# A change to a kernel

A Trainium2 kernel in raw Bass. Each change is traced through the code before it is run; then its result is given, and at the end why.

## The inputs

From the reference program:

~~~python
kernel_name = 'mk_macaron_d1_jaxref_r8_023bc1'
_drawn_inputs = setup_inputs
def setup_inputs(seed: int=0):
    np.random.seed(seed)
    _w = jnp.asarray
    def _L0_attn_setup():
        import jax, jax.numpy as jnp
        import numpy as np
        KEY_DIM = 16
        key = jax.random.key(seed)
        k1, k2, k3, k4, k5 = jax.random.split(key, 5)
        B, N, D, H, KD, VD = (2, 256, 128, 16, 16, 64)
        return {'x': jax.random.normal(k1, (B, N, D), dtype=jnp.float32), 'query_proj': jax.random.normal(k2, (H, KD, D), dtype=jnp.float32) * 0.02, 'key_proj': jax.random.normal(k3, (H, KD, D), dtype=jnp.float32) * 0.02, 'value_proj': jax.random.normal(k4, (H, VD, D), dtype=jnp.float32) * 0.02, 'output_proj': jax.random.normal(k5, (D, H, VD), dtype=jnp.float32) * 0.02}
    _L0_attn_in = _L0_attn_setup()
    def _L0_ffn_setup():
        import jax, jax.numpy as jnp
        import numpy as np
        NS, L, H = (8, 256, 128)
        M, E, K = (512, 8, 2)
        EPS = 1e-09
        key = jax.random.key(seed)
        ks = jax.random.split(key, 5)
        s = 0.02
        return {'x': jax.random.normal(ks[0], (NS, L, H), jnp.float32), 'Wr': jax.random.normal(ks[1], (H, E), jnp.float32) * s, 'br': jnp.zeros((E,), jnp.float32), 'W1': jax.random.normal(ks[2], (E, H, M), jnp.float32) * s, 'b1': jnp.zeros((E, M), jnp.float32), 'W2': jax.random.normal(ks[3], (E, M, H), jnp.float32) * s, 'b2': jnp.zeros((E, H), jnp.float32)}
    _L0_ffn_in = _L0_ffn_setup()
    _d = {'L0_attn_x': _L0_attn_in['x'], 'L0_attn_query_proj': _L0_attn_in['query_proj'], 'L0_attn_key_proj': _L0_attn_in['key_proj'], 'L0_attn_value_proj': _L0_attn_in['value_proj'], 'L0_attn_output_proj': _L0_attn_in['output_proj'], 'L0_ffn_Wr': _L0_ffn_in['Wr'], 'L0_ffn_br': _L0_ffn_in['br'], 'L0_ffn_W1': _L0_ffn_in['W1'], 'L0_ffn_b1': _L0_ffn_in['b1'], 'L0_ffn_W2': _L0_ffn_in['W2'], 'L0_ffn_b2': _L0_ffn_in['b2']}
    _x0 = _d['L0_attn_x']
    _d['L0_attn_x'] = jax.random.normal(jax.random.fold_in(jax.random.key(seed), 1), (2, 1024, 128), dtype=_x0.dtype)
    del _x0
    return _d
def setup_inputs(seed=0):
    import zlib
    import numpy as np
    out = dict(_drawn_inputs(seed))
    spreads = {'L0_ffn_br': (0.0, 0.1), 'L0_ffn_b1': (0.0, 0.469), 'L0_ffn_b2': (0.0, 0.1)}
    factors = {'L0_attn_query_proj': 8.0,
     'L0_attn_key_proj': 8.0,
     'L0_attn_value_proj': 8.0,
     'L0_attn_output_proj': 8.0}
    for name, (base, spread) in spreads.items():
        noise = np.random.default_rng([zlib.crc32(name.encode()), seed]).standard_normal(out[name].shape)
        drawn = base * np.exp(spread * noise) if base else spread * noise
        out[name] = jnp.asarray(drawn.astype(out[name].dtype))
    for name, factor in factors.items():
        out[name] = (out[name] * factor).astype(out[name].dtype)
    return out
~~~

## The kernel

This version passes the check below. Parts that the changes do not touch are left out, as marked.

~~~python
import concourse.bass as bass
from concourse import mybir
from contextlib import ExitStack
F32 = mybir.dt.float32
F32R = mybir.dt.float32r
I32 = mybir.dt.int32
ALU = mybir.AluOpType
ACT = mybir.ActivationFunctionType
AX = mybir.AxisListType
P = 128
D = 128
B, N = 2, 1024
TOK = B * N
NT = TOK // P
GR = TOK // 512
TPG = NT // GR
E, M = 8, 512
MC = M // P
H, KD, VD = 16, 16, 64
MT = N // P
NP = H // 2
PAIRS = B * NP
LN_EPS = 1e-5
EPS = 1e-9
SCALE = float(KD) ** -0.5
C_ID, C_PRI = 0, P
C_W = P + E
ERING, VRING, SLOTS, LEAD = 8, 4, 3, 5
HPB = 2 * NP * MT
SPB = NP * MT
SETS = 4
HT = NT // B
TILES = 2 * HT + E - 1
QT = 4
QUADS = -(-TILES // QT)
STAGE = 2 * TILES
ROW = D + 1
RSB = D + 4
XRING, YRING = 10, 16
BLANK = 4 * N
WITHIN = "a tile's expert is a count of E - 1 comparisons"
SUMS, SUMS_PER = TILES + 7, 2
NORMED = SUMS + 2 * HT // SUMS_PER + 1
FRONT, RANKED, PLACED, SENT = 2, 8, 9, 10
BASE = 16512
def macaron_kernel(nc, x, cst, wqk, wv, wo, wr, br, w1, b1, w2, b2, out):
    ctx = ExitStack()
    with ctx:
        def sem(name):
            return ctx.enter_context(nc.semaphore(name))
        ps = ctx.enter_context(nc.psum_tensor("ps", [P, 8 * 512], F32))
        def bank(b, n=1):
            return ps[:, b * 512:(b + n) * 512]
        class Zone:
            def __init__(self, at):
                self.at = at
            def put(self, name, shape, dt):
                t = nc.alloc_sbuf_tensor_at(name, shape, dt, offset=self.at)
                n = 4
# ... lines 60 to 72 left out
        warm = z.put("warm", [P, 8], F32)
# ... lines 74 to 76 left out
        ones = z.put("ones", [P, P], F32R)
        below = z.put("below", [P, P], F32R)
# ... lines 79 to 107 left out
        V = z.put("V", [P, MT, H * VD], F32)
# ... lines 109 to 130 left out
        e1hi0 = zv.put("e1hi0", [P, E * M], F32R)
# ... lines 132 to 177 left out
        yl = (yl0, yl1, yl2, yl3)
        qkd = nc.dram_tensor("qk_parts", [2, H, KD, 2, TOK], F32, kind="Internal").ap()
        e1hid = nc.dram_tensor("e1_high", [P, E * M], F32, kind="Internal").ap()
        e1lod = nc.dram_tensor("e1_low", [P, E * M], F32, kind="Internal").ap()
        b1d = nc.dram_tensor("b1_rows", [E, M], F32, kind="Internal").ap()
        b2d = nc.dram_tensor("b2_rows", [E, D], F32, kind="Internal").ap()
        slots = [nc.dram_tensor(f"slots{s}", [TILES * P, ROW], F32, kind="Internal").ap() for s in range(SETS)]
        picked = [nc.dram_tensor(f"picked{s}", [2 * N, D], F32, kind="Internal").ap() for s in range(SETS)]
# ... lines 186 to 189 left out
        s_fill, s_pat, s_ids = sem("s_fill"), sem("s_pat"), sem("s_ids")
        s_e1 = [sem(f"s_e1_{i}") for i in range(4)]
        s_e1hi, s_e1lo, s_e1d = sem("s_e1hi"), sem("s_e1lo"), sem("s_e1d")
# ... lines 193 to 199 left out
        s_out = sem("s_out")
        r_back, r_res, r_st, r_mv, r_eps, r_rstd = (sem(n) for n in ("r_back", "r_res", "r_st", "r_mv", "r_eps", "r_rstd"))
        r_xn, r_twin, r_fwd, r_xf = (sem(n) for n in ("r_xn", "r_twin", "r_fwd", "r_xf"))
        r_logit, r_pr, r_sh, r_ex, r_chain = (sem(n) for n in ("r_logit", "r_pr", "r_sh", "r_ex", "r_chain"))
        r_sel, r_rank, r_rk, r_pos, r_te = (sem(n) for n in ("r_sel", "r_rank", "r_rk", "r_pos", "r_te"))
        s_sent = [sem(f"s_sent{s}") for s in range(SETS)]
        s_yl = [sem(f"s_yl{s}") for s in range(SETS)]
        s_sum = [sem(f"s_sum{s}") for s in range(SETS)]
        s_xs = [sem(f"s_xs{u}") for u in range(XRING)]
        s_yd = [sem(f"s_yd{u}") for u in range(YRING)]
        s_xt, s_thi, s_tlo, s_h, s_pre = (sem(n) for n in ("s_xt", "s_thi", "s_tlo", "s_h", "s_pre"))
        s_gel, s_ht, s_hts, s_y, s_ysb = (sem(n) for n in ("s_gel", "s_ht", "s_hts", "s_y", "s_ysb"))
        n_st, n_mv, n_eps, n_rstd, n_xn, n_fwd, n_hi, n_lo = (
# ... lines 213 to 220 left out
        def tile_of(J):
            s, j = divmod(J, TILES)
            q, tt = divmod(j, QT)
            return s, s * QUADS + q, tt
        def quad_size(Q):
            return min(QT, TILES - Q % QUADS * QT)
        def quad_end(Q):
            s, q = divmod(Q, QUADS)
            return s * TILES + q * QT + quad_size(Q)
        def wait_scattered(eng, J):
            for u in range(YRING):
                n = len([k for k in range(J) if k % YRING == u])
                if n:
                    eng.wait_ge(s_yd[u], 16 * n)
        def logit_cols(s):
            return bank((7, 6, 2, 7)[s])[:, 0:HT * E]
        def rank_cols(s):
            return bank((7, 6, 7, 7)[s])[:, HT * E:(2 * HT + 1) * E]
        def forward_bank(s, g):
            return ((4, 5), (0, 1), (2, 3), (7, 7))[s][g]
        def turned_bank(b, g):
            return ((7, 7), (2, 3))[b][g]
        def outproj_bank(b, g):
            return ((4, 5), (6, 7))[b][g]
        def y_cols(J):
            return bank(5 + J % 2)[:, 0:D]
        UNITS = [(what, hg, g) for hg in range(2) for g in range(2) for what in range(2)]
        UPB = len(UNITS)
        VPB = 2 * MT
        ST = 2 * 16
        PAIR_DMAS = 4
        def value_bank(v):
            return (6, 7, 4, 5)[v % 4]
        def value_tile(v):
            t, half = divmod(v % VPB, 2)
            return V[:, t, half * 512:(half + 1) * 512]
        VALUES = ((0,), (1,), (2,), (3,), (4, 5), (6, 7), (8, 9), (10, 11))
        def slot_bank(u):
            return 2 * (u % HPB % SLOTS)
        def first_step(k):
            return k * MT
        def last_step(k):
            return k * MT + MT - 1
        def load_quad(sp, Q):
            s, q = divmod(Q, QUADS)
            if q == 0:
                sp.wait_ge(s_sent[s], 16 * 2 * HT)
            if Q >= XRING:
                wait_scattered(sp, quad_end(Q - XRING))
            n = quad_size(Q)
            sp.dma_start(xs[s // 2][:, Q % XRING, 0:n, 0:ROW],
                         slots[s][q * QT * P:(q * QT + n) * P, :].rearrange("(j p) r -> p j r", p=P)
                         ).then_inc(s_xs[Q % XRING], 16)
        def load_picked(sp, s):
            wait_scattered(sp, (s + 1) * TILES)
            for k in range(2):
                sp.dma_start(yl[s][:, k, :, :], picked[s][k * N:(k + 1) * N, :].rearrange("(t p) d -> p t d", p=P)
                             ).then_inc(s_yl[s], 16)
        def blank_slots(sp, s):
            if s < 2:
                sp.dma_start(slots[s].rearrange("(p j) r -> p (j r)", p=P), blanks[:, :]).then_inc(s_blank[s], 16)
                return
            sp.dma_start(slots[s].rearrange("(j p) r -> p j r", p=P),
                         blank[:, 0:ROW].unsqueeze(1).broadcast_to([P, TILES, ROW])).then_inc(s_blank[s], 16)
        def load_biases(sp, f):
            sp.dma_start(b1bc[:, :], b1d.rearrange("e m -> (e m)").unsqueeze(0).broadcast_to([P, E * M])
                         ).then_inc(s_b1[f], 16)
# ... lines 288 to 347 left out
        def sync_program(sp):
            def load_x(g):
                sp.dma_start(xt[:, g * TPG:(g + 1) * TPG, :], x_v[g]).then_inc(s_x[g], 16)
# ... lines 351 to 374 left out
            sp.dma_start(wo_sb[:, :, :], wo.rearrange("(p hh) v d -> (hh v) p d", hh=2)).then_inc(s_wo, 16)
            sp.dma_start(e1hid, e1hi0[:, :].bitcast(F32)).then_inc(s_e1d, 16)
            sp.dma_start(e1lod, e1lo0[:, :].bitcast(F32)).then_inc(s_e1d, 16)
            for Q in range(QUADS, 2 * QUADS):
# ... lines 379 to 384 left out
            sp.wait_ge(s_vs, B * SPB)
            for Q in range(2 * QUADS, 4 * QUADS):
                load_quad(sp, Q)
                if Q == 3 * QUADS + 3:
                    load_picked(sp, 2)
            for g in range(2):
                sp.wait_ge(s_sum[2], HT + (g + 1) * TPG)
                sp.dma_start(out_v[g], xt[:, g * TPG:(g + 1) * TPG, :]).then_inc(s_out, 16)
            load_picked(sp, 3)
            for g in range(2, 4):
                sp.wait_ge(s_sum[3], HT + (g - 1) * TPG)
                sp.dma_start(out_v[g], xt[:, g * TPG:(g + 1) * TPG, :]).then_inc(s_out, 16)
            sp.wait_ge(s_out, 16 * GR)
        def tensor_program(pe):
            def forward(s, g):
                pe.wait_ge(r_xn, 2 * s + g + 1)
                for t in range(TPG):
                    last = nc.tensor.transpose(bank(forward_bank(s, g))[:, t * P:(t + 1) * P],
                                               xa[s][:, 0, g * TPG + t, 0:D], ident)
                last.then_inc(r_fwd, 1)
            def logits(s):
                pe.wait_ge(r_xf, 2 * s + 2)
                for t in range(HT):
                    last = nc.tensor.matmul(logit_cols(s)[:, t * E:(t + 1) * E], xf2[:, t, :], wr_sb[:, :],
                                            start=True, stop=True)
                last.then_inc(r_logit, 1)
            def rank(s):
                pe.wait_ge(r_sel, s + 1)
                nc.tensor.matmul(rank_cols(s), below[:, :], sel[:, s % 2, :], start=True, stop=False)
                for j in range(1, HT + 1):
                    last = nc.tensor.matmul(rank_cols(s)[:, j * E:], ones[:, :], sel[:, s % 2, 0:(HT + 1 - j) * E],
                                            start=False, stop=(j == HT))
                last.then_inc(r_rank, 1)
            def turned(b, g):
                pe.wait_ge(n_xn, 2 * b + g + 1)
                for t in range(TPG):
                    last = nc.tensor.transpose(bank(turned_bank(b, g))[:, t * P:(t + 1) * P], xn[:, g * TPG + t, :], ident)
                last.then_inc(n_fwd, 1)
            expert = {}
            def turn(Q):
                f = Q // (2 * QUADS)
                pe.wait_ge(s_xs[Q % XRING], 16 * (Q // XRING + 1))
                if Q:
                    pe.wait_ge(s_tlo, Q)
                for tt in range(quad_size(Q)):
                    last = nc.tensor.transpose(bank(4)[:, tt * P:(tt + 1) * P], xs[f][:, Q % XRING, tt, 0:D], ident)
                last.then_inc(s_xt, 1)
# ... lines 432 to 468 left out
                                            start=(mc == 0), stop=(mc == MC - 1))
                last.then_inc(s_y, 1)
            def beside(J):
                f, j = divmod(J, STAGE)
                if f == 0:
                    for g in range(2):
                        if j == NORMED + 4 + g:
                            if g:
                                pe.wait_ge(n_lo, 1)
                            turned(0, g)
                else:
                    for g in range(2):
                        if j == FRONT + g:
                            if g:
                                pe.wait_ge(r_xf, 2 * 3 + 1)
                            forward(3, g)
                    if j == FRONT + 3:
                        logits(3)
                    if j == RANKED:
                        rank(3)
            def stage(f):
                first = f * STAGE
                if f:
                    pe.wait_ge(s_e1b, 32)
                else:
                    pe.wait_ge(s_e1lo, 4)
                turn(f * 2 * QUADS)
                for J in range(first, first + STAGE + 2):
                    if J < first + STAGE:
                        s, Q, tt = tile_of(J)
                        hidden(J)
                        if tt == 1 and Q + 1 < 2 * (f + 1) * QUADS:
                            turn(Q + 1)
                        beside(J)
                    if first + 1 <= J <= first + STAGE:
                        middle(J - 1)
                    if J == first + 2:
                        pe.wait_ge(s_e2[f], 16)
                    if J >= first + 2:
                        output(J - 2)
# ... lines 509 to 531 left out
            def scores(b, heads):
                heads = [u for u in heads if u < (b + 1) * HPB]
                for half in range(2):
                    for u in heads:
                        t, x = divmod(u, 2)
                        k, m = divmod(t, MT)
                        if half == 0 and m == 0 and x == 0:
                            pe.wait_ge(s_pair[k % 2], 16 * PAIR_DMAS * (k // 2 + 1))
                        if half == 0 and u - b * HPB >= SLOTS:
                            pe.wait_ge(s_max, u - SLOTS + 1)
                        rows = slice(x * 64, (x + 1) * 64)
                        last = nc.tensor.matmul(bank(slot_bank(u) + half), ks[rows, k % 2, m * P:(m + 1) * P],
                                                qs[rows, k % 2, half * 512:(half + 1) * 512], start=True, stop=True)
                        if half == 1:
                            last.then_inc(s_s, 1)
# ... lines 547 to 557 left out
            def loop(b):
                first = b * SPB
                for t in range(first, first + SPB):
                    scores(b, [2 * t + LEAD, 2 * t + LEAD + 1])
                    if b == 0 and t == first + SPB - 1:
                        pe.wait_ge(s_max, HPB)
                        for g in range(2):
                            turned(1, g)
                    products(t, 0)
                    if b and t == first:
                        pe.wait_ge(r_rk, 3)
                    products(t, 1)
            def outproj(b, g):
                if g == 0:
                    pe.wait_ge(s_o[0], NP * (b + 1))
                    pe.wait_ge(s_o[1], NP * (b + 1))
                for tt in range(TPG):
                    j = g * TPG + tt
                    for p in range(NP):
                        last = nc.tensor.matmul(bank(outproj_bank(b, g))[:, tt * D:(tt + 1) * D],
                                                oT[:, p, j * P:(j + 1) * P], wo_sb[:, p, :],
                                                start=(p == 0), stop=(p == NP - 1))
                last.then_inc(r_back, 1)
            pe.wait_ge(s_id, 16)
            forward(0, 0)
            forward(0, 1)
            pe.wait_ge(s_wr, 16)
            logits(0)
            pe.wait_ge(s_pat, 2)
            pe.wait_ge(s_ids, 1)
            rank(0)
            forward(1, 0)
            forward(1, 1)
            logits(1)
            rank(1)
            stage(0)
            pe.wait_ge(s_wlo, 2)
            pe.wait_ge(s_ysb, STAGE)
            pe.wait_ge(r_rk, 2)
            for u in range(UPB):
                queries(u)
                for v in VALUES[u]:
# ... lines 600 to 642 left out
            pe.wait_ge(s_vd, VPB)
            scores(1, [HPB + 2])
            rank(2)
            scores(1, [HPB + 3, HPB + 4])
            loop(1)
            pe.wait_ge(s_max, 2 * HPB)
            for g in range(2):
                outproj(1, g)
            pe.wait_ge(r_res, 4)
            stage(1)
        def scalar_program(act):
            def forward(s, g):
                act.wait_ge(r_fwd, 2 * s + g + 1)
                if s and g == 0:
                    act.wait_ge(r_logit, s)
                nc.scalar.activation(xf2[:, g * TPG:(g + 1) * TPG, :],
                                     bank(forward_bank(s, g)).rearrange("p (t d) -> p t d", d=P), ACT.Copy).then_inc(r_xf, 1)
            def twin(s, g):
                act.wait_ge(r_xn, 2 * s + g + 1)
                at = slice(g * TPG, (g + 1) * TPG)
                nc.scalar.activation(xa[s][:, 1, at, 0:D], xa[s][:, 0, at, 0:D], ACT.Copy).then_inc(r_twin, 1)
            def exponents(s):
                act.wait_ge(r_sh, s + 1)
                nc.scalar.activation(sex[:, s % 2, :, :], spr[:, s % 2, :, :], ACT.Exp).then_inc(r_ex, 1)
            def turned(b, g):
                act.wait_ge(n_fwd, 2 * b + g + 1)
                nc.scalar.activation(xhi[:, g * 512:(g + 1) * 512], bank(turned_bank(b, g)), ACT.Copy).then_inc(n_hi, 1)
            def high(Q):
                f = Q // (2 * QUADS)
                act.wait_ge(s_xt, Q + 1)
                if Q >= 2:
                    act.wait_ge(s_h, quad_end(Q - 2))
                n = quad_size(Q) * P
                nc.scalar.activation(thi[f][:, Q % 2, 0:n], bank(4)[:, 0:n], ACT.Copy).then_inc(s_thi, 1)
# ... lines 677 to 682 left out
            def copied(J):
                f = J // STAGE
                act.wait_ge(s_ht, J + 1)
                if J >= 2:
                    act.wait_ge(s_y, J - 1)
                nc.scalar.activation(hts[f][:, J % 2, :], bank(2 + J % 2), ACT.Copy).then_inc(s_hts, 1)
            def beside(J):
                f, j = divmod(J, STAGE)
                if f == 0:
                    if j == 6:
                        act.wait_ge(s_wqk, 16)
                        nc.scalar.activation(wqkhi[:, :], wqkraw[:, :], ACT.Copy).then_inc(s_whi, 1)
                    if j == 8:
                        act.wait_ge(s_wv, 16)
                        nc.scalar.activation(wvhi[:, :], wvraw[:, :], ACT.Copy).then_inc(s_whi, 1)
                    for g in range(2):
                        if j == NORMED + 4 + g:
                            turned(0, g)
                else:
                    for g in range(2):
                        if j == FRONT + g:
                            forward(3, g)
                        if j == FRONT + 3 + g:
                            twin(3, g)
                    if j == RANKED + 1:
                        exponents(3)
            def stage(f):
                first = f * STAGE
                high(f * 2 * QUADS)
                for J in range(first, first + STAGE + 1):
                    if J < first + STAGE:
                        s, Q, tt = tile_of(J)
                        if tt == 1 and Q + 1 < 2 * (f + 1) * QUADS:
                            high(Q + 1)
                        beside(J)
                    if J >= first + 1:
                        copied(J - 1)
                    if J < first + STAGE:
                        gelu(J)
# ... lines 722 to 738 left out
            def loop(b, done):
                first = b * HPB
                for u in range(first + done, first + HPB):
                    exps(u)
                    for k in range(b * NP, (b + 1) * NP - 1):
                        if u == 2 * last_step(k) + 5:
                            second_half(k)
                if b == 0:
                    for g in range(2):
                        turned(1, g)
                second_half((b + 1) * NP - 1)
# ... lines 750 to 786 left out
            exps(HPB)
            exps(HPB + 1)
            exponents(2)
            loop(1, 2)
            nc.scalar.activation(warm[:, 3:4], mhalf[:, 0:1], ACT.Gelu)
            stage(1)
        def vector_program(dve):
            def residual(s, g):
                b = s % 2
                dve.wait_ge(r_back, 2 * (s - 2) + g + 1)
                at = (2 * b + g) * TPG
                xg = xt[:, at:at + TPG, :]
                nc.vector.tensor_tensor(xg, xg, bank(outproj_bank(b, g)).rearrange("p (t d) -> p t d", d=D),
                                        ALU.add).then_inc(r_res, 1)
                dve.wait_ge(r_res, 2 * (s - 2) + g + 1)
            def statistics(at, done_st, done_mv, count):
                for t in range(at, at + TPG):
                    last = nc.vector.bn_stats(stats[:, t, :], xt[:, t, :])
                last.then_inc(done_st, 1)
                dve.wait_ge(done_st, count)
                for t in range(at, at + TPG):
                    last = nc.vector.bn_aggr(mv[:, t, :], stats[:, t, :])
                last.then_inc(done_mv, 1)
            def route_statistics(s, g):
                statistics((2 * (s % 2) + g) * TPG, r_st, r_mv, 2 * s + g + 1)
            def scaled(s, g):
                dve.wait_ge(r_rstd, 2 * s + g + 1)
                if s == 3 and g == 0:
                    dve.wait_ge(s_sent[2], 16 * 2 * HT)
                for t in range(TPG):
                    a = (2 * (s % 2) + g) * TPG + t
                    last = nc.vector.tensor_scalar(xa[s][:, 0, g * TPG + t, 0:D], xt[:, a, :], mv[:, a, 0:1], rstd[:, a:a + 1],
                                                   ALU.subtract, ALU.mult)
                last.then_inc(r_xn, 1)
            chained = [0]
            def link(ins):
                chained[0] += 1
                return ins.then_inc(r_chain, 1)
            def linked():
                dve.wait_ge(r_chain, chained[0])
            def over(t):
                return t.unsqueeze(2).broadcast_to([P, HT, E])
            def twice(t):
                return t.unsqueeze(1).broadcast_to([P, 2, HT, E])
            def route_pick(s):
                u = s % 2
                prio = priority.unsqueeze(1).broadcast_to([P, HT, E])
                pr, gw, rest, pick = spr[:, u, :, :], sgw[:, u, :, :], srest[:, u, :, :], spick[:, u, :, :, :]
                col = [scol[:, u, i, :] for i in range(6)]
                dve.wait_ge(r_logit, s + 1)
                nc.vector.tensor_tensor(pr, logit_cols(s).rearrange("p (t e) -> p t e", e=E),
                                        br_sb[:, :].unsqueeze(1).broadcast_to([P, HT, E]), ALU.add).then_inc(r_pr, 1)
                dve.wait_ge(r_pr, s + 1)
                link(nc.vector.tensor_reduce(col[0], pr, AX.X, ALU.max))
                linked()
                nc.vector.tensor_tensor(pr, pr, over(col[0]), ALU.subtract).then_inc(r_sh, 1)
                dve.wait_ge(r_sh, s + 1)
                link(nc.vector.scalar_tensor_tensor(gw, pr, 0.0, prio, ALU.is_equal, ALU.mult))
                linked()
                link(nc.vector.tensor_reduce(col[1], gw, AX.X, ALU.max))
                linked()
                link(nc.vector.tensor_tensor(pick[:, 0, :, :], gw, over(col[1]), ALU.is_equal))
                linked()
                link(nc.vector.scalar_tensor_tensor(rest, pick[:, 0, :, :], -3.0e38, pr, ALU.mult, ALU.add))
                linked()
                link(nc.vector.tensor_reduce(col[0], rest, AX.X, ALU.max))
                linked()
                link(nc.vector.tensor_tensor(gw, rest, over(col[0]), ALU.is_equal))
                linked()
                link(nc.vector.tensor_tensor(gw, gw, prio, ALU.mult))
                linked()
                link(nc.vector.tensor_reduce(col[1], gw, AX.X, ALU.max))
                linked()
                link(nc.vector.tensor_tensor(pick[:, 1, :, :], gw, over(col[1]), ALU.is_equal))
                linked()
                nc.vector.tensor_tensor(sel[:, u, 0:HT * E].rearrange("p (t e) -> p t e", e=E), pick[:, 0, :, :],
                                        pick[:, 1, :, :], ALU.add).then_inc(r_sel, 1)
            def rank_copy(s):
                dve.wait_ge(r_rank, s + 1)
                nc.vector.tensor_copy(srk[:, s % 2, :], rank_cols(s)).then_inc(r_rk, 1)
            def route_place(s):
                u = s % 2
                gw, pick, prod = sgw[:, u, :, :], spick[:, u, :, :, :], sprod[:, u, :, :, :]
                rk, num, base = srk[:, u, :], snum[:, u, :], sbase[:, u, :]
                dve.wait_ge(r_rk, s + 1)
                link(nc.vector.tensor_tensor(scmp[:, u, :, :], rk[:, HT * E:].unsqueeze(2).broadcast_to([P, E, HT]),
                                             full[:, :].unsqueeze(1).broadcast_to([P, E, HT]), ALU.is_gt))
                linked()
                link(nc.vector.tensor_reduce(num[:, 1:E + 1], scmp[:, u, :, :], AX.X, ALU.add))
                linked()
                link(nc.vector.tensor_tensor_scan(base, ones[:, 0:E].bitcast(F32), num[:, 0:E], 0.0, ALU.mult, ALU.add))
                linked()
                link(nc.vector.scalar_tensor_tensor(gw, base.unsqueeze(1).broadcast_to([P, HT, E]), float(P),
                                                    rk[:, 0:HT * E].rearrange("p (t e) -> p t e", e=E), ALU.mult, ALU.add))
                linked()
                link(nc.vector.tensor_tensor(prod, pick, twice(gw), ALU.mult))
                linked()
                with nc.allow_low_precision(reason="whole numbers below 2 ** 13"):
                    nc.vector.tensor_reduce(spos[:, u, :, :], prod, AX.X, ALU.add).then_inc(r_pos, 1)
                link(nc.vector.tensor_tensor(stcmp[:, :, :], base[:, 1:E].unsqueeze(1).broadcast_to([P, QT * QUADS, E - 1]),
                                             steps[:, :].unsqueeze(2).broadcast_to([P, QT * QUADS, E - 1]), ALU.is_le))
                linked()
                with nc.allow_low_precision(reason="whole numbers below 2 ** 13"):
                    nc.vector.tensor_reduce(ste[:, u, :], stcmp[:, :, :], AX.X, ALU.add).then_inc(r_te, 1)
            def route_gate(s):
                u = s % 2
                ex, pick, prod, val = sex[:, u, :, :], spick[:, u, :, :, :], sprod[:, u, :, :, :], sval[:, u, :, :]
                col = [scol[:, u, i, :] for i in range(6)]
                dve.wait_ge(r_ex, s + 1)
                dve.wait_ge(r_pos, s + 1)
                link(nc.vector.tensor_reduce(col[2], ex, AX.X, ALU.add))
                link(nc.vector.tensor_tensor(prod, pick, twice(ex), ALU.mult))
                linked()
                link(nc.vector.tensor_reduce(val, prod, AX.X, ALU.add))
                linked()
                link(nc.vector.tensor_tensor(col[3], val[:, 0, :], val[:, 1, :], ALU.add))
                for into in (4, 5):
                    linked()
                    link(nc.vector.scalar_tensor_tensor(col[into], col[2 * into - 6], EPS, col[3], ALU.mult, ALU.add))
                linked()
                link(nc.vector.reciprocal(col[4], col[5]))
                linked()
                nc.vector.scalar_tensor_tensor(sgate[:, u, :, :], val, 0.5, col[4].unsqueeze(1).broadcast_to([P, 2, HT]),
                                               ALU.mult, ALU.mult).then_inc(r_gate, 1)
            def sums(s, i):
                k, t = divmod(i, HT)
                a = s % 2 * HT + t
                if i == 0:
                    dve.wait_ge(s_yl[s], 32)
                    dve.wait_ge(r_gate, s + 1)
                if k:
                    dve.wait_ge(s_sum[s], t + 1)
                nc.vector.scalar_tensor_tensor(xt[:, a, :], yl[s][:, k, t, :], sgate[:, s % 2, k, t:t + 1], xt[:, a, :],
                                               ALU.mult, ALU.add).then_inc(s_sum[s], 1)
            def norm_statistics(b, g):
                if g == 0:
                    dve.wait_ge(s_sum[b], 2 * HT)
                statistics((2 * b + g) * TPG, n_st, n_mv, 2 * b + g + 1)
            def norm_scaled(b, g):
                dve.wait_ge(n_rstd, 2 * b + g + 1)
                for t in range(TPG):
                    a = (2 * b + g) * TPG + t
                    last = nc.vector.tensor_scalar(xn[:, g * TPG + t, :], xt[:, a, :], mv[:, a, 0:1], rstd[:, a:a + 1],
                                                   ALU.subtract, ALU.mult)
                last.then_inc(n_xn, 1)
            def norm_low(b, g):
                cols = slice(g * 512, (g + 1) * 512)
                dve.wait_ge(n_hi, 2 * b + g + 1)
                nc.vector.tensor_tensor(xlo[:, cols], bank(turned_bank(b, g)), xhi[:, cols].bitcast(F32),
                                        ALU.subtract).then_inc(n_lo, 1)
            expert = {}
            def low(Q):
                f = Q // (2 * QUADS)
                dve.wait_ge(s_thi, Q + 1)
                n = quad_size(Q) * P
                nc.vector.tensor_tensor(tlo[f][:, Q % 2, 0:n], bank(4)[:, 0:n], thi[f][:, Q % 2, 0:n].bitcast(F32),
                                        ALU.subtract).then_inc(s_tlo, 1)
# ... lines 944 to 968 left out
            def beside(J):
                f, j = divmod(J, STAGE)
                s = 2 * f
                if f == 0:
# ... lines 973 to 977 left out
                        nc.vector.tensor_tensor(wvlo[:, :], wvraw[:, :], wvhi[:, :].bitcast(F32), ALU.subtract).then_inc(s_wlo, 1)
                    for g in range(2):
                        if j == NORMED + g:
                            norm_statistics(0, g)
                        if j == NORMED + 3 + g:
                            norm_scaled(0, g)
                        if j == NORMED + 4 + g:
                            norm_low(0, g)
                else:
                    if j == FRONT + 4:
                        route_pick(3)
                    if j == RANKED:
                        rank_copy(3)
                    if j == PLACED:
                        route_place(3)
                    if j == PLACED + 3:
                        route_gate(3)
                if SUMS <= j < SUMS + 2 * HT // SUMS_PER:
                    for i in range(SUMS_PER):
                        sums(s, SUMS_PER * (j - SUMS) + i)
            def stage(f):
                first = f * STAGE
                low(f * 2 * QUADS)
                for J in range(first, first + STAGE + 2):
                    if J < first + STAGE:
                        s, Q, tt = tile_of(J)
                        biased(J)
                        if tt == 1 and Q + 1 < 2 * (f + 1) * QUADS:
                            low(Q + 1)
                    if J >= first + 2:
                        result(J - 2)
                    if J < first + STAGE:
                        beside(J)
# ... lines 1011 to 1017 left out
            def maxima(u):
                c = u % ERING
                dve.wait_ge(s_s, u + 1)
                if u >= ERING:
                    dve.wait_ge(s_av[1], (u - ERING) // 2 + 1)
                nc.vector.tensor_scalar(ef[:, c, :], bank(slot_bank(u), 2), -1.0, None, ALU.mult, ALU.min,
                                        accum_out=nmax[:, c:c + 1]).then_inc(s_max, 1)
# ... lines 1025 to 1031 left out
            def loop(b, done):
                first = b * HPB
                for u in range(first + done, first + HPB):
                    maxima(u)
                    if u % 2 == 1 and u - first >= 3:
                        inverses((u - 3) // 2)
                    for k in range(b * NP, (b + 1) * NP - 1):
                        if u == 2 * last_step(k) + 5:
                            first_half(k)
                    if b == 0 and u == NORM_HEAD:
                        for g in range(2):
                            norm_statistics(1, g)
                    if b and u - first == 8:
                        route_place(2)
                    if b and u - first == 14:
                        route_gate(2)
                inverses((b + 1) * SPB - 1)
                if b == 0:
                    for g in range(2):
                        norm_low(1, g)
                first_half((b + 1) * NP - 1)
# ... lines 1053 to 1107 left out
            route_pick(2)
            values(VPB + 15)
            maxima(HPB + 1)
            maxima(HPB + 2)
            rank_copy(2)
            loop(1, 3)
            for g in range(2):
                residual(3, g)
                route_statistics(3, g)
            scaled(3, 0)
            scaled(3, 1)
            stage(1)
            for i in range(2 * HT):
                sums(3, i)
        def pool_program(pool):
            def patterns():
                nc.gpsimd.memset(ones[:, :].bitcast(F32), 1.0)
                nc.gpsimd.memset(blank[:, :], 0.0).then_inc(s_pat, 1)
                nc.gpsimd.iota(home[:, :, :], [[N, 2], [P, HT]], base=0, channel_multiplier=1)
                nc.gpsimd.iota(steps_i[:, :], [[1, QT * QUADS]], base=0, channel_multiplier=0)
                nc.gpsimd.iota(full_i[:, :], [[P, HT]], base=0, channel_multiplier=0).then_inc(s_iota, 1)
                pool.wait_ge(s_pat, 1)
                nc.gpsimd.memset(blank[:, D:D + 1].bitcast(I32), BLANK)
                pool.wait_ge(s_zero, 1)
                nc.gpsimd.memset(blanks[:, :].rearrange("p (j r) -> p j r", r=ROW)[:, :, D].bitcast(I32), BLANK)
                nc.gpsimd.affine_select(below[:, :], ones[:, :], [[1, P]], ALU.is_gt, 0.0, base=0,
                                        channel_multiplier=-1).then_inc(s_pat, 1)
            def numbers():
                pool.wait_ge(s_iota, 1)
                nc.gpsimd.tensor_copy(steps[:, :], steps_i[:, :])
                nc.gpsimd.tensor_copy(full[:, :], full_i[:, :])
# ... lines 1139 to 1149 left out
            def route_inverse(s, g):
                inverse((2 * (s % 2) + g) * TPG, r_mv, r_eps, r_rstd, 2 * s + g + 1)
            def norm_inverse(b, g):
                inverse((2 * b + g) * TPG, n_mv, n_eps, n_rstd, 2 * b + g + 1)
            def norm_scaled(b, g):
                pool.wait_ge(n_rstd, 2 * b + g + 1)
                for t in range(TPG):
                    a = (2 * b + g) * TPG + t
                    last = nc.gpsimd.tensor_scalar(xn[:, g * TPG + t, :], xt[:, a, :], mv[:, a, 0:1], rstd[:, a:a + 1],
                                                   ALU.subtract, ALU.mult)
                last.then_inc(n_xn, 1)
            def send(s, i):
                k, t = divmod(i, HT)
                if i == 0:
                    pool.wait_ge(s_blank[s], 16)
                    pool.wait_ge(r_pos, s + 1)
                    pool.wait_ge(r_xn, 2 * s + 2)
                if k == 1 and t == 0:
                    pool.wait_ge(r_twin, 2 * s + 2)
                nc.gpsimd.indirect_dma_start(slots[s], bass.IndirectOffsetOnAxis(spos[:, s % 2, k, t:t + 1], 0),
                                             xa[s][:, k, t, 0:ROW], None, bounds_check=TILES * P - 1,
                                             oob_is_err=False).then_inc(s_sent[s], 16)
            def scatter(J):
                s, Q, tt = tile_of(J)
                f = s // 2
                pool.wait_ge(s_ysb, J + 1)
                nc.gpsimd.indirect_dma_start(picked[s],
                                             bass.IndirectOffsetOnAxis(xs[f][:, Q % XRING, tt, D:D + 1].bitcast(I32), 0),
                                             ysb[f][:, J % YRING, :], None, bounds_check=2 * N - 1,
                                             oob_is_err=False).then_inc(s_yd[J % YRING], 16)
            def sums(s, i):
                k, t = divmod(i, HT)
                a = s % 2 * HT + t
                if i == 0:
                    pool.wait_ge(s_yl[s], 32)
                    pool.wait_ge(r_gate, s + 1)
                y = yl[s][:, k, t, :]
                nc.gpsimd.tensor_scalar(y, y, sgate[:, s % 2, k, t:t + 1], None, ALU.mult).then_inc(s_gated, 1)
                pool.wait_ge(s_gated, i + 1)
                if k:
                    pool.wait_ge(s_sum[s], t + 1)
                nc.gpsimd.tensor_tensor(xt[:, a, :], xt[:, a, :], y, ALU.add).then_inc(s_sum[s], 1)
            def scaled_values(t):
                k, m = divmod(t, MT)
                p = k % NP
                r = 2 * (t % VRING)
                pool.wait_ge(s_rs, t + 1)
                if t >= VRING:
                    pool.wait_ge(s_av[1], t - VRING + 1)
                nc.gpsimd.tensor_tensor(vs[:, t % VRING, :].rearrange("q (h v) -> q h v", h=2),
                                        V[:, m, p * 2 * VD:(p + 1) * 2 * VD].rearrange("q (h v) -> q h v", h=2),
                                        rsum[:, r:r + 2].unsqueeze(2).broadcast_to([P, 2, VD]),
                                        ALU.mult).then_inc(s_vs, 1)
            nc.gpsimd.memset(mhalf[:, :], -0.5).then_inc(s_fill, 1)
            patterns()
            pool.wait_ge(s_fill, 1)
            for g in range(2):
                route_inverse(0, g)
            for g in range(2):
                route_inverse(1, g)
            numbers()
            for s in range(2):
                for i in range(2 * HT):
                    send(s, i)
            for J in range(STAGE):
                if J == NORMED:
                    norm_inverse(0, 0)
                if J == NORMED + 1:
                    norm_inverse(0, 1)
                scatter(J)
            for t in range(SPB):
# ... lines 1221 to 1236 left out
            for j in range(SENT):
                scatter(STAGE + j)
            for i in range(2 * HT):
                send(3, i)
            for j in range(SENT, STAGE):
                scatter(STAGE + j)
        s_zero = sem("s_zero")
        r_gate, s_gated, s_iota = sem("r_gate"), sem("s_gated"), sem("s_iota")
        SUM_STEP, SEND_STEP = 6, 10
        NORM_HEAD, NORM_STEP = 2 * (SUM_STEP + 2 * HT) + 4, SUM_STEP + 2 * HT + 6
        block = ctx.enter_context(nc.Block())
        @block.sync
        def _(sp):
            sync_program(sp)
        @block.gpsimd
        def _(pool):
            pool_program(pool)
        @block.scalar
        def _(act):
            scalar_program(act)
        @block.vector
        def _(dve):
            vector_program(dve)
        @block.tensor
        def _(pe):
            tensor_program(pe)
def kernel(L0_attn_x, L0_attn_query_proj, L0_attn_key_proj, L0_attn_value_proj, L0_attn_output_proj,
# ... lines 1264 to 1287 left out
    for name, a in arrays.items():
        a = np.ascontiguousarray(a)
        feed[f"in_{name}"] = a
        args.append(nc.dram_tensor(f"in_{name}", a.shape, F32, kind="ExternalInput").ap())
    args.append(nc.dram_tensor("out_0", (B, N, D), F32, kind="ExternalOutput").ap())
# ... lines 1293 to 1295 left out
~~~

## The check

Each version is built for the chip and then run in the instruction-level simulator with its race detector on. The run must end, and the outputs must be finite and agree with the reference within bounds. A version can fail by a data race, a semaphore race, a deadlock, NaN or inf, wrong values, a read of memory that it has not written, or a refusal by the build. The simulator fills memory that was never written with NaN and refuses most reads of bytes that still belong to an earlier tile.

## Change 1, to the kernel above

~~~diff
--- before.py
+++ after.py
@@ -39,9 +39,10 @@
 XRING, YRING = 10, 16
 BLANK = 4 * N
 WITHIN = "a tile's expert is a count of E - 1 comparisons"
-SUMS, SUMS_PER = TILES + 7, 2
-NORMED = SUMS + 2 * HT // SUMS_PER + 1
-FRONT, RANKED, PLACED, SENT = 2, 8, 9, 10
+SUMS, SUMS_PER = (TILES + 5, TILES + 9), 2
+NORMED = SUMS[0] + 2 * HT // SUMS_PER + 1
+LOGITS, PICKED, RANKED, PLACED, SENT = 2, 3, 5, 6, 4
+WARM = (30, 14, 20)
 BASE = 16512
 def macaron_kernel(nc, x, cst, wqk, wv, wo, wr, br, w1, b1, w2, b2, out):
     ctx = ExitStack()
@@ -203,7 +204,7 @@
         r_logit, r_pr, r_sh, r_ex, r_chain = (sem(n) for n in ("r_logit", "r_pr", "r_sh", "r_ex", "r_chain"))
         r_sel, r_rank, r_rk, r_pos, r_te = (sem(n) for n in ("r_sel", "r_rank", "r_rk", "r_pos", "r_te"))
         s_sent = [sem(f"s_sent{s}") for s in range(SETS)]
-        s_yl = [sem(f"s_yl{s}") for s in range(SETS)]
+        s_yl = [[sem(f"s_yl{s}_{g}") for g in range(2)] for s in range(SETS)]
         s_sum = [sem(f"s_sum{s}") for s in range(SETS)]
         s_xs = [sem(f"s_xs{u}") for u in range(XRING)]
         s_yd = [sem(f"s_yd{u}") for u in range(YRING)]
@@ -242,6 +243,10 @@
             return ((7, 7), (2, 3))[b][g]
         def outproj_bank(b, g):
             return ((4, 5), (6, 7))[b][g]
+        def sum_of(i):
+            g, r = divmod(i, 2 * TPG)
+            k, t = divmod(r, TPG)
+            return g, k, g * TPG + t
         def y_cols(J):
             return bank(5 + J % 2)[:, 0:D]
         UNITS = [(what, hg, g) for hg in range(2) for g in range(2) for what in range(2)]
@@ -273,9 +278,11 @@
                          ).then_inc(s_xs[Q % XRING], 16)
         def load_picked(sp, s):
             wait_scattered(sp, (s + 1) * TILES)
-            for k in range(2):
-                sp.dma_start(yl[s][:, k, :, :], picked[s][k * N:(k + 1) * N, :].rearrange("(t p) d -> p t d", p=P)
-                             ).then_inc(s_yl[s], 16)
+            for g in range(2):
+                for k in range(2):
+                    at = k * N + g * 512
+                    sp.dma_start(yl[s][:, k, g * TPG:(g + 1) * TPG, :],
+                                 picked[s][at:at + 512, :].rearrange("(t p) d -> p t d", p=P)).then_inc(s_yl[s][g], 16)
         def blank_slots(sp, s):
             if s < 2:
                 sp.dma_start(slots[s].rearrange("(p j) r -> p (j r)", p=P), blanks[:, :]).then_inc(s_blank[s], 16)
@@ -388,11 +395,11 @@
                 if Q == 3 * QUADS + 3:
                     load_picked(sp, 2)
             for g in range(2):
-                sp.wait_ge(s_sum[2], HT + (g + 1) * TPG)
+                sp.wait_ge(s_sum[2], (g + 1) * 2 * TPG)
                 sp.dma_start(out_v[g], xt[:, g * TPG:(g + 1) * TPG, :]).then_inc(s_out, 16)
             load_picked(sp, 3)
             for g in range(2, 4):
-                sp.wait_ge(s_sum[3], HT + (g - 1) * TPG)
+                sp.wait_ge(s_sum[3], (g - 1) * 2 * TPG)
                 sp.dma_start(out_v[g], xt[:, g * TPG:(g + 1) * TPG, :]).then_inc(s_out, 16)
             sp.wait_ge(s_out, 16 * GR)
         def tensor_program(pe):
@@ -472,17 +479,16 @@
                 f, j = divmod(J, STAGE)
                 if f == 0:
                     for g in range(2):
-                        if j == NORMED + 4 + g:
+                        if j == NORMED + 5 + g:
                             if g:
                                 pe.wait_ge(n_lo, 1)
                             turned(0, g)
                 else:
                     for g in range(2):
-                        if j == FRONT + g:
-                            if g:
-                                pe.wait_ge(r_xf, 2 * 3 + 1)
+                        if j == g:
+                            pe.wait_ge((r_res, r_xf)[g], (4, 2 * 3 + 1)[g])
                             forward(3, g)
-                    if j == FRONT + 3:
+                    if j == LOGITS:
                         logits(3)
                     if j == RANKED:
                         rank(3)
@@ -492,7 +498,8 @@
                     pe.wait_ge(s_e1b, 32)
                 else:
                     pe.wait_ge(s_e1lo, 4)
-                turn(f * 2 * QUADS)
+                if f == 0:
+                    turn(0)
                 for J in range(first, first + STAGE + 2):
                     if J < first + STAGE:
                         s, Q, tt = tile_of(J)
@@ -578,18 +585,26 @@
                                                 oT[:, p, j * P:(j + 1) * P], wo_sb[:, p, :],
                                                 start=(p == 0), stop=(p == NP - 1))
                 last.then_inc(r_back, 1)
+            def warm_up(n, w):
+                for _ in range(n):
+                    nc.tensor.matmul(bank(3)[:, 0:w.shape[1]], ones[:, :], w, start=True, stop=True)
+            pe.wait_ge(s_pat, 2)
+            warm_up(WARM[0], below[:, :])
             pe.wait_ge(s_id, 16)
             forward(0, 0)
             forward(0, 1)
             pe.wait_ge(s_wr, 16)
             logits(0)
-            pe.wait_ge(s_pat, 2)
             pe.wait_ge(s_ids, 1)
+            warm_up(WARM[1], below[:, :])
             rank(0)
             forward(1, 0)
             forward(1, 1)
             logits(1)
             rank(1)
+            pe.wait_ge(s_e1lo, 4)
+            pe.wait_ge(s_sent[0], 16 * (2 * HT - 3))
+            warm_up(WARM[2], e1hi0[:, 0:M])
             stage(0)
             pe.wait_ge(s_wlo, 2)
             pe.wait_ge(s_ysb, STAGE)
@@ -646,9 +661,9 @@
             scores(1, [HPB + 3, HPB + 4])
             loop(1)
             pe.wait_ge(s_max, 2 * HPB)
-            for g in range(2):
-                outproj(1, g)
-            pe.wait_ge(r_res, 4)
+            outproj(1, 0)
+            turn(2 * QUADS)
+            outproj(1, 1)
             stage(1)
         def scalar_program(act):
             def forward(s, g):
@@ -696,16 +711,14 @@
                         act.wait_ge(s_wv, 16)
                         nc.scalar.activation(wvhi[:, :], wvraw[:, :], ACT.Copy).then_inc(s_whi, 1)
                     for g in range(2):
-                        if j == NORMED + 4 + g:
+                        if j == NORMED + 5 + g:
                             turned(0, g)
                 else:
                     for g in range(2):
-                        if j == FRONT + g:
+                        if j == g:
                             forward(3, g)
-                        if j == FRONT + 3 + g:
+                        if j == PICKED + g:
                             twin(3, g)
-                    if j == RANKED + 1:
-                        exponents(3)
             def stage(f):
                 first = f * STAGE
                 high(f * 2 * QUADS)
@@ -790,6 +803,7 @@
             loop(1, 2)
             nc.scalar.activation(warm[:, 3:4], mhalf[:, 0:1], ACT.Gelu)
             stage(1)
+            exponents(3)
         def vector_program(dve):
             def residual(s, g):
                 b = s % 2
@@ -909,18 +923,17 @@
                 nc.vector.scalar_tensor_tensor(sgate[:, u, :, :], val, 0.5, col[4].unsqueeze(1).broadcast_to([P, 2, HT]),
                                                ALU.mult, ALU.mult).then_inc(r_gate, 1)
             def sums(s, i):
-                k, t = divmod(i, HT)
+                g, k, t = sum_of(i)
                 a = s % 2 * HT + t
-                if i == 0:
-                    dve.wait_ge(s_yl[s], 32)
+                if i % (2 * TPG) == 0:
+                    dve.wait_ge(s_yl[s][g], 32)
                     dve.wait_ge(r_gate, s + 1)
                 if k:
-                    dve.wait_ge(s_sum[s], t + 1)
+                    dve.wait_ge(s_sum[s], i - TPG + 1)
                 nc.vector.scalar_tensor_tensor(xt[:, a, :], yl[s][:, k, t, :], sgate[:, s % 2, k, t:t + 1], xt[:, a, :],
                                                ALU.mult, ALU.add).then_inc(s_sum[s], 1)
             def norm_statistics(b, g):
-                if g == 0:
-                    dve.wait_ge(s_sum[b], 2 * HT)
+                dve.wait_ge(s_sum[b], (g + 1) * 2 * TPG)
                 statistics((2 * b + g) * TPG, n_st, n_mv, 2 * b + g + 1)
             def norm_scaled(b, g):
                 dve.wait_ge(n_rstd, 2 * b + g + 1)
@@ -981,23 +994,22 @@
                             norm_statistics(0, g)
                         if j == NORMED + 3 + g:
                             norm_scaled(0, g)
-                        if j == NORMED + 4 + g:
+                        if j == NORMED + 6 + g:
                             norm_low(0, g)
                 else:
-                    if j == FRONT + 4:
+                    if j == PICKED:
                         route_pick(3)
                     if j == RANKED:
                         rank_copy(3)
                     if j == PLACED:
                         route_place(3)
-                    if j == PLACED + 3:
-                        route_gate(3)
-                if SUMS <= j < SUMS + 2 * HT // SUMS_PER:
+                if SUMS[f] <= j < SUMS[f] + 2 * HT // SUMS_PER:
                     for i in range(SUMS_PER):
-                        sums(s, SUMS_PER * (j - SUMS) + i)
+                        sums(s, SUMS_PER * (j - SUMS[f]) + i)
             def stage(f):
                 first = f * STAGE
-                low(f * 2 * QUADS)
+                if f == 0:
+                    low(0)
                 for J in range(first, first + STAGE + 2):
                     if J < first + STAGE:
                         s, Q, tt = tile_of(J)
@@ -1111,12 +1123,15 @@
             maxima(HPB + 2)
             rank_copy(2)
             loop(1, 3)
-            for g in range(2):
-                residual(3, g)
-                route_statistics(3, g)
+            residual(3, 0)
+            route_statistics(3, 0)
+            low(2 * QUADS)
             scaled(3, 0)
+            residual(3, 1)
+            route_statistics(3, 1)
             scaled(3, 1)
             stage(1)
+            route_gate(3)
             for i in range(2 * HT):
                 sums(3, i)
         def pool_program(pool):
@@ -1178,16 +1193,16 @@
                                              ysb[f][:, J % YRING, :], None, bounds_check=2 * N - 1,
                                              oob_is_err=False).then_inc(s_yd[J % YRING], 16)
             def sums(s, i):
-                k, t = divmod(i, HT)
+                g, k, t = sum_of(i)
                 a = s % 2 * HT + t
-                if i == 0:
-                    pool.wait_ge(s_yl[s], 32)
+                if i % (2 * TPG) == 0:
+                    pool.wait_ge(s_yl[s][g], 32)
                     pool.wait_ge(r_gate, s + 1)
                 y = yl[s][:, k, t, :]
                 nc.gpsimd.tensor_scalar(y, y, sgate[:, s % 2, k, t:t + 1], None, ALU.mult).then_inc(s_gated, 1)
                 pool.wait_ge(s_gated, i + 1)
                 if k:
-                    pool.wait_ge(s_sum[s], t + 1)
+                    pool.wait_ge(s_sum[s], i - TPG + 1)
                 nc.gpsimd.tensor_tensor(xt[:, a, :], xt[:, a, :], y, ALU.add).then_inc(s_sum[s], 1)
             def scaled_values(t):
                 k, m = divmod(t, MT)
~~~

### Trace

1. Hunks in order.
   - Constants: `SUMS` becomes a pair, `NORMED` uses `SUMS[0]`, and the set-3 stages move. `WARM` is new.
   - `s_yl` becomes `[s][g]`. `sum_of` is new, and `load_picked` issues four DMAs per set.
   - The output waits on `s_sum[2]` and `s_sum[3]` become `(g+1)*2*TPG` and `(g-1)*2*TPG`.
   - PE `beside`: `turned(0, g)` moves to `NORMED + 5 + g`; `forward(3, g)` (bank 7) moves to j = 0, 1; `logits(3)` to 2; `rank(3)` to 5.
   - PE: `turn(12)` (bank 4) moves between the two `outproj(1, ·)` calls. `warm_up` writes bank 3. A new wait is placed on `s_sent[0]`.
   - ACT: `turned`, `forward(3)` and `twin(3)` move; `exponents(3)` goes after `stage(1)`.
   - DVE: `sums` order and `norm_statistics` waits change. `norm_low(0, g)` moves to `NORMED + 6 + g`, `low(12)` moves before `scaled(3, 0)`, and `route_gate(3)` goes after `stage(1)`.
   - Pool: `sums` follows the new order.

2. Constants. NT = 16, TPG = 4, HT = 8, TILES = 23, STAGE = 46, QUADS = 6. `SUMS` = (28, 32). `NORMED` = 28 + 8 + 1 = 37. The last use is `NORMED + 6 + 1` = 44, below 46, so every call is still made.

3. `sum_of`. i = 0 gives (0,0,0), i = 4 gives (0,1,0), i = 8 gives (1,0,4) and i = 15 gives (1,1,7). For k = 1, i = 4 waits `s_sum >= 1` and i = 15 waits 12. Sum i = 11, the first addition to the same column t = 7, makes the count 12. The statistics and output waits of 8 and 16 cover groups 0 and 1. Each `s_yl[s][g]` receives exactly two DMAs, 32, matching `wait_ge(s_yl[s][g], 32)`. The row slice `k*N + g*512` covers tiles 4g to 4g+3. This is consistent.

4. Can the early `wait_ge(s_pat, 2)` on PE block? Pool runs `patterns()`, with its wait on `s_zero`, before `route_inverse(0, 0)`. `forward(0, 0)` already needs `r_xn`, which needs that inverse. No new cycle is made. `ones` and `below` are written by then.

5. Warm-up operands. `below` is 128 wide and `e1hi0[:, 0:M]` is 512 wide, one bank. Bank 3 is next written by PE and read by ACT `copied(1)` after `s_ht`. Starting forwards use banks 4, 5, 0, 1 and logits/rank use 7 and 6. Nothing conflicts.

6. `pe.wait_ge(s_sent[0], 16 * (2 * HT - 3))` waits 208 while up to 16 scatters, 256 in all, may be in flight. Can different increments meet it? The Trainium skill's DMA page says engines finish independently and an intermediate count does not tell which bytes have landed. No memory read depends on this wait: the warm-up reads `ones` and `e1hi0` and writes bank 3. It only delays. A detector could still object, so this stays a possible semaphore race.

7. `turn(12)` early. It waits `s_xs[2] >= 32` and `s_tlo >= 12`. The load needs `s_sent[2]` and `s_vs`, not `outproj(1, 1)`. Bank 4 was score space, released by `s_max >= 2*HPB`. The outproj banks are 6 and 7. `high(12)` and `low(12)` now write `thi[1]` and `tlo[1]` while `outproj(1, 1)` may read `oT` and `wo_sb`; the addresses are left out, so nothing is decided there.

8. Set 3. PE at j = 0 waits `r_res >= 4` before bank 7 is overwritten. At j = 1 it waits `r_xf >= 7`, from ACT's j = 0. `logits(3)` waits `r_xf >= 8`. `rank(3)` at j = 5 waits `r_sel >= 4`, made by DVE at j = 3, whose `result(47)` needs PE's `output(47)`, issued at PE's j = 3. No cycle. `route_gate(3)` waits `r_ex`, which ACT makes after its stage, and neither stage needs it.

9. Stage 0 normalisation. PE has:
   `if j == NORMED + 5 + g: if g: pe.wait_ge(n_lo, 1)`.
   For g = 1 this is j = 43. DVE has `if j == NORMED + 6 + g: norm_low(0, g)`, so g = 0 is also at j = 43. Before the change the pair was `NORMED + 5` on PE against `NORMED + 4` on DVE, one trip earlier. Do the engines meet within trip 43?

10. PE's trip J = 43: `hidden(43)`, a possible `turn`, `beside(43)`, then `middle(42)`, then `output(41)`. J = 43 is s = 1, local tile 20, tt = 0, so no turn. In `beside(43)` PE stops at `n_lo >= 1`. `output(40)` was the last output issued, so `s_y` reaches 41 at most.

11. DVE's trip J = 43: `biased(43)`, no `low`, then `result(41)`, then `beside(43)` with `norm_low(0, 0)`. The body of `result` is left out, but it produces tile 41's result, counted by `s_ysb`, from `y_cols(41)`, which `output(41)` fills; `output` ends in `last.then_inc(s_y, 1)`. So `result(41)` needs `s_y` at 42. That increment stands behind PE's wait.

12. Could anything else raise `n_lo`? The only increment is in `norm_low`. Its stage-0 calls are j = 43 and 44, and the b = 1 calls sit in DVE's later `loop(0)`. Could a queue overtake? PE's wait is in its own program ahead of `output(41)`, and DVE's queue is strict FIFO. The cycle is PE `n_lo` → DVE `norm_low(0, 0)` → DVE `result(41)` → PE `output(41)` → PE `n_lo`. It holds on every schedule.

13. Is trip 43 reached? `norm_scaled(0, 0)` runs at j = 40 and `(0, 1)` at 41. Pool's `norm_inverse` at J = 37 and 38 comes behind scatters 36 and 37, whose results come at DVE trips 38 and 39. `turned(0, 0)` at PE j = 42 finds `n_xn >= 1`. ACT copies it at j = 42. The run gets there.

14. Weighing. The partial-count wait on `s_sent[0]` comes earlier but guards no data and is only possibly reported. The hidden layout behind `thi[1]` is undecided. The cycle at trip 43 of stage 0 is certain given that `result` waits for its own output. The forecast is a deadlock.

Verdict before the run: it deadlocks (chance of passing: 4 in 100).

### Result

The version failed with a semaphore race.

~~~text
SemaphoreRace: PE (I-6698) waits for semaphore $157 s_sent0 >= 208, which can be met by Pool (I-688) (incremented it to 16), Pool (I-691) (incremented it to 32), Pool (I-694) (incremented it to 48), Pool (I-697) (incremented it to 64), Pool (I-700) (incremented it to 80), Pool (I-703) (incremented it to 96), Pool (I-706) (incremented it to 112), Pool (I-709) (incremented it to 128), Pool (I-713) (incremented it to 144), Pool (I-716) (incremented it to 160), Pool (I-719) (incremented it to 176), Pool (I-722) (incremented it to 192), Pool (I-725) (incremented it to 208) and also by Pool (I-697) (incremented it to 64), Pool (I-700) (incremented it to 80), Pool (I-703) (incremented it to 96), Pool (I-706) (incremented it to 112), Pool (I-709) (incremented it to 128), Pool (I-713) (incremented it to 144), Pool (I-716) (incremented it to 160), Pool (I-719) (incremented it to 176), Pool (I-722)
~~~

## Trying a fix

Step 6 suspected it: PE's `s_sent0` wait for 208 counts 13 of the 16 scatters, and Pool (I-688) to (I-725), or a set skipping early ones, can meet it; the message is cut. With the scatters unordered, only 256 fixes the set. Step 12's `n_lo` cycle lies behind it and is mended too.

~~~diff
--- before.py
+++ after.py
@@ -604,5 +604,5 @@
             rank(1)
             pe.wait_ge(s_e1lo, 4)
-            pe.wait_ge(s_sent[0], 16 * (2 * HT - 3))
+            pe.wait_ge(s_sent[0], 16 * 2 * HT)
             warm_up(WARM[2], e1hi0[:, 0:M])
             stage(0)
@@ -995,5 +995,5 @@
                         if j == NORMED + 3 + g:
                             norm_scaled(0, g)
-                        if j == NORMED + 6 + g:
+                        if j == NORMED + 5 + g:
                             norm_low(0, g)
                 else:
~~~

At 256 every increment of `s_sent[0]` is counted. `turn(0)` already needs loads that wait for that count, so no new cycle arises. `norm_low(0, 0)` moves to trip 42, where it needs only that trip's `output(40)` and copy; PE's trip 43 then finds `n_lo` at 1. The left-out addresses of `thi[1]` and `tlo[1]` beside `outproj(1, 1)`, and the left-out calls around `load_picked`, remain the main risk; passing is likelier than not. Chance of passing: 80 in 100.

The patched version passed the check.

The run confirms that the two hunks together pass, though not on a chip. The wait for 256 cures the race; it gives up the overlap of the last warm-up with whichever scatters had not landed at a count of 208; that warm-up did not need them. The text above the patch calls the `n_lo` cycle a fact, but it rests on the left-out body of `result`. No run showed it or tested the `norm_low` hunk alone, so that hunk is not proven.

## Why change 1 failed

The message gives the rule: increments that nothing orders must not be able to meet one wait in different sets. With several DMAs in flight on one semaphore, an increment left uncounted is safe only when it is ordered after the wait or after the counted increments. The scatters have neither order.

Before the change, PE had no printed wait on `s_sent[0]`, and `load_quad` waits with `sp.wait_ge(s_sent[s], 16 * 2 * HT)`, which leaves no increment over.

A chip would not be harmed by the partial wait: `warm_up` touches none of the scattered data, and the count reaches its total in any case.

The trace in hindsight. Step 6 reached the cause but left it at "a possible semaphore race", because "No memory read depends on this wait". It weighed the race by whether data was endangered, and the check's rule has no such condition.

Step 14 repeated the error with "only possibly reported". It ranked the race below a cycle at trip 43 of `stage(0)`, though the wait stands before `stage(0)` in PE's program.

Step 7 left out one wait of quad 12's load: `wait_scattered(sp, quad_end(Q - XRING))` applies too, since 12 ≥ XRING.

The cycle of steps 9 to 12 is likely real, given that `result` waits for its own output, but no run showed it. The patched version does not have it: `norm_low(0, 0)` runs in DVE's trip 42, behind `result(40)`, whose `output(40)` PE issues in trip 42, before it waits for `n_lo` in trip 43.

To carry over. When a change adds a wait on a semaphore that several DMAs in flight increment, compare its threshold with the total outstanding. A threshold below that total is a semaphore race for this check, even when the wait guards no data, unless every increment left out is ordered after the wait or after the increments that the wait counts.
